# A change to a kernel

A Trainium2 kernel in raw Bass. Each change is traced through the code before it is run; then its result is given, and at the end why.

## The inputs

The reference program's inputs, by name, type and shape:

~~~text
x: float32 [8, 1024, 64]
adj: int32 [1024, 1024]
L0_gnn_W: float32 [64, 64]
L0_gnn_a: float32 [128, 1]
L1_gnn_W_self: float32 [64, 64]
L1_gnn_b_self: float32 [64]
L1_gnn_W_neigh: float32 [64, 64]
L1_gnn_b_neigh: float32 [64]
L1_gnn_ln_gamma: float32 [64]
L1_gnn_ln_beta: float32 [64]
L2_gnn_w0: float32 [1, 1]
L2_gnn_b0: float32 [1]
L2_gnn_wa: float32 [64]
L2_gnn_ba: float32 [64]
L3_gnn_W: float32 [64, 64]
L3_gnn_a: float32 [128, 1]
~~~

## The kernel

This version passes the check below.

~~~python
from contextlib import ExitStack
import concourse.bass as bass
from concourse import mybir
ALU = mybir.AluOpType
ACT = mybir.ActivationFunctionType
F32 = mybir.dt.float32
BF16 = mybir.dt.bfloat16
I32 = mybir.dt.int32
AX_X = mybir.AxisListType.X
P = 128
ATT0, MEAN, CHAN, ATT3 = range(4)
LAYERS = 4
EPS = 1e-5
SLOPE = 0.2
BIG = float(2.0 ** 100)
BIG_E = float(2.0 ** 80)
def build(nc, x_in, adj_in, w_in, out):
    B, N, D = x_in.shape
    T = N // P
    G = D + 2
    V = D + 1
    VQ = 2 * V
    CH = T // 2
    SPLIT = 2
    NR = 6
    with ExitStack() as ctx:
        def sb(name, shape, dt=F32):
            return ctx.enter_context(nc.sbuf_tensor(name, shape, dt))
        def ps(name, shape):
            return ctx.enter_context(nc.psum_tensor(name, shape, F32))
        def sem(name):
            return ctx.enter_context(nc.semaphore(name))
        x = sb("x", [P, B, T, D])
        maskT = sb("maskT", [P, T, N], BF16)
        nmaskT = sb("nmaskT", [P, T, N], BF16)
        deg = sb("deg", [P, T])
        deg1 = sb("deg1", [P, T])
        rdeg = sb("rdeg", [P, T])
        lone = sb("lone", [P, T])
        some = sb("some", [P, T])
        base = sb("base", [P, T, D])
        ones = sb("ones", [P, P])
        ident = sb("ident", [P, P])
        identb = sb("identb", [P, P], BF16)
        onesb = sb("onesb", [P, 1], BF16)
        avg = sb("avg", [P, 1])
        mhalf = sb("mhalf", [P, T])
        mone = sb("mone", [P, 1])
        rows = sb("rows", [1, NR * D + 2])
        par_rows = sb("par_rows", [P, NR * D + 2])
        k0 = sb("k0", [P, 1])
        b0 = sb("b0", [P, 1])
        wnat = [sb(f"wnat{g}", [D, D]) for g in range(2)]
        wtr = [sb(f"wtr{g}", [D, D]) for g in range(2)]
        acol = [sb(f"acol{g}", [D, 2]) for g in range(2)]
        arep = [sb(f"arep{g}", [D, P]) for g in range(2)]
        wext = [sb(f"wext{g}", [P, 2 * G]) for g in range(2)]
        wconv = sb("wconv", [P, 4 * D])
        wstack = [sb(f"wstack{g}", [P, D]) for g in range(2)]
        w1rep = [sb(f"w1rep{g}", [P, P]) for g in range(2)]
        lnsum = sb("lnsum", [P, T])
        cent = sb("cent", [P, T, D])
        sq = sb("sq", [P, T, D])
        var = sb("var", [P, T])
        vare = sb("vare", [P, T])
        rstd = sb("rstd", [P, T])
        h = sb("h", [P, 2, T, D])
        hT = sb("hT", [P, T // 2, P])
        hp = sb("hp", [P, 2, T, G + 2])
        s1bc = sb("s1bc", [P, N])
        hc = sb("hc", [P, 2, T, 2 * D])
        ab = sb("ab", [P, T, D])
        rl = sb("rl", [P, T, D])
        sp = sb("sp", [P, T, D])
        feat = sb("feat", [P, 2, T, D])
        sc = sb("sc", [P, 2, T, D])
        selfp = sb("selfp", [P, 2, T, D])
        smx = sb("smx", [P, P])
        mcol = sb("mcol", [D, 1])
        diag = sb("diag", [D, 2 * D])
        hsum = sb("hsum", [P, 2])
        hm = sb("hm", [P, 2, D])
        s2big = sb("s2big", [P, 2, T])
        z08 = sb("z08", [P, T])
        pre = sb("pre", [P, 4, T])
        ex = sb("ex", [P, 2, 4, T])
        vq = sb("vq", [P, 2, T])
        ee = sb("ee", [P, T, D])
        reach = sb("reach", [P, T, N], BF16)
        C = sb("C", [P, 2, T, N], BF16)
        miss = sb("miss", [P, 2, SPLIT, N], BF16)
        adj = C[:].rearrange("p a t n -> p (a t n)").bitcast(I32).rearrange("p (t n) -> p t n", t=T)
        mask = nmaskT
        top = sb("top", [P, 2, T, VQ])
        rest = sb("rest", [P, 2, T, VQ])
        low = sb("low", [P, 2, T, VQ], BF16)
        num = sb("num", [P, 2, T, VQ])
        den = sb("den", [P, T])
        rden = sb("rden", [P, T, D])
        att = sb("att", [P, T, D])
        em1 = sb("em1", [P, T, D])
        en = sb("en", [P, T, D])
        so = sb("so", [P, T, D])
        conv = sb("conv", [P, T, D])
        sr = sb("sr", [P, T, D])
        osum = sb("osum", [P, T])
        ovar = sb("ovar", [P, T])
        ovare = sb("ovare", [P, T])
        orstd = sb("orstd", [P, T])
        oc, osq = em1, en
        acc = ps("acc", [P, CH, 512])
        tp = ps("tp", [P, 2, 512])
        pj = ps("pj", [P, 2, 512])
        MEANS = P
        MAXIMA = P + D
        DEG = 2 * VQ
        def mask_bank(t):
            return acc[:, t % CH].bitcast(BF16).rearrange("p (j i) -> p j i", i=P)
        names = """x_in0 x_in1 x_in2 w_in row_in const_g ident_g identb_g rows_ps rows_sb wt_ps wt_sb arep_sb wa_ps wa_sb
            mask_nat mask_tr maskT_dve maskT_act acc_free nmask_dve nmask_act deg_ps deg_sb deg1_sb base_sb base2_sb scal_sb
            ln_sum ln_cent ln_sq ln_ss ln_var ln_rstd h_done tr_done hT_done pj_done s1_done hp_done s1bc_done hc_done
            ab_done e1_done ln1_done rl_done feat_done sc1_done sc_done
            self_done smx_done mxt_done mcol_done diag_done mbc_done hm_done s2big_done z08_done pre_done ex_done
            vq_done reach_done c_done miss_done scm_done ee_done chE_done topcopy_done top_done rest_done low_done main_done
            diff_done den_done rden_done att_done filled_done pos_done en_done em1_done
            conv_done conv_relu_done osum_done ocent_done osq_done oss_done ovar_done orstd_done
            onorm_done ogamma_done obeta_done x_done out_done""".split() + [f"adj_in{k}" for k in range(T // 2)]
        S = {n: sem(n) for n in names}
        def item(l, b):
            return B * l + b + 1
        def att_item(l, b):
            return B * (l // 3) + b + 1
        def avg_item(l, b):
            return B * (0, 0, 1, 2)[l] + b + 1
        def tr_item(l, b):
            return B * (0, 1, 1, 2)[l] + b + 1
        def freed(l, b, c):
            return CH * (item(l, b) - 1) + c
        def upper(t):
            return t.bitcast(BF16).rearrange("p t (v two) -> p t v two", two=2)[:, :, :, 1]
        def spread(t, d):
            return t.unsqueeze(2).to_broadcast([P, t.shape[1], d])
        def along(r):
            return r.unsqueeze(1).to_broadcast([P, T, r.shape[1]])
        width = (VQ, D, 2 * D, VQ)
        ATT = (ATT0, ATT3)
        def very_first(it):
            return isinstance(it[1], int) and it == (0, 0)
        def par_row(n):
            return par_rows[:, n * D:(n + 1) * D]
        B_SELF, B_NEIGH, GAMMA, BETA, WA, BA = range(NR)
        def walk(step):
            def walk_layer(l, fori):
                nxt = (lambda b: (l + 1, b)) if l + 1 < LAYERS else (lambda b: None)
                step((l, 2), (l, 1), (l, 0), (l - 1, B - 1) if l else None, 0)
                step((l, 3), (l, 2), (l, 1), (l, 0), 1)
                with fori(2, B - 3, 2) as b:
                    step((l, b + 2), (l, b + 1), (l, b), (l, b - 1), 0)
                    step((l, b + 3), (l, b + 2), (l, b + 1), (l, b), 1)
                step(nxt(0), (l, B - 1), (l, B - 2), (l, B - 3), 0)
                step(nxt(1), nxt(0), (l, B - 1), (l, B - 2), 1)
            return walk_layer
        def run(eng, step):
            walk_layer = walk(step)
            for l in range(LAYERS):
                walk_layer(l, eng.Fori)
            step(None, None, None, (LAYERS - 1, B - 1), 0)
        block = ctx.enter_context(nc.Block())
        @block.sync
        def _(sync):
            xv = x_in.rearrange("b (p t) d -> p b (t d)", t=T)
            xs = x[:].rearrange("p b t d -> p b (t d)")
            sync.dma_start(xs[:, 0:1], xv[:, 0:1]).then_inc(S["x_in0"], 16)
            for g, (w, a) in enumerate(((w_in["L0_gnn_W"], w_in["L0_gnn_a"]), (w_in["L3_gnn_W"], w_in["L3_gnn_a"]))):
                sync.dma_start(wnat[g][:], w).then_inc(S["w_in"], 16)
                for c in range(2):
                    sync.dma_start(acol[g][:, c:c + 1], a[c * D:(c + 1) * D, :]).then_inc(S["w_in"], 16)
            sync.dma_start(xs[:, 1:2], xv[:, 1:2]).then_inc(S["x_in1"], 16)
            for n, name in enumerate(("L1_gnn_b_self", "L1_gnn_b_neigh", "L1_gnn_ln_gamma", "L1_gnn_ln_beta",
                                      "L2_gnn_wa", "L2_gnn_ba")):
                sync.dma_start(rows[0:1, n * D:(n + 1) * D], w_in[name].rearrange("(o d) -> o d", o=1)).then_inc(S["row_in"], 16)
            sync.dma_start(rows[0:1, NR * D:NR * D + 1], w_in["L2_gnn_w0"]).then_inc(S["row_in"], 16)
            sync.dma_start(rows[0:1, NR * D + 1:NR * D + 2],
                           w_in["L2_gnn_b0"].rearrange("(o d) -> o d", o=1)).then_inc(S["row_in"], 16)
            sync.wait_ge(S["const_g"], 1)
            for half in range(2):
                q, o = slice(half * D, half * D + D), half * 2 * D
                sync.dma_start(wconv[q, o:o + D], w_in["L1_gnn_W_self"]).then_inc(S["row_in"], 16)
                sync.dma_start(wconv[q, o + D:o + 2 * D], w_in["L1_gnn_W_neigh"]).then_inc(S["row_in"], 16)
            sync.dma_start(xs[:, 2:B], xv[:, 2:B]).then_inc(S["x_in2"], 16)
            ov = out.rearrange("b (p t) d -> p b (t d)", t=T)
            for b in range(B):
                sync.wait_ge(S["x_done"], item(ATT3, b))
                sync.dma_start(ov[:, b:b + 1], xs[:, b:b + 1]).then_inc(S["out_done"], 16)
            sync.wait_ge(S["out_done"], 16 * B)
        W_IN, ROW_IN = 16 * 6, 16 * 12
        @block.gpsimd
        def _(pool):
            g = nc.gpsimd
            g.memset(ones[:], 1.0)
            g.memset(onesb[:], 1.0)
            g.memset(avg[:], 1.0 / N)
            g.memset(mhalf[:], -0.5)
            g.memset(mone[:], -1.0)
            g.memset(smx[:], 0.0)
            g.memset(wext[0][:], 0.0)
            g.memset(wext[1][:], 0.0)
            g.memset(wconv[:], 0.0)
            g.memset(hp[:, :, :, G:G + 1], 1.0)
            g.memset(ident[:], 0.0).then_inc(S["const_g"], 1)
            pool.wait_ge(S["const_g"], 1)
            g.affine_select(out=ident[:], in_=ident[:], compare_op=ALU.not_equal, fill=1.0, base=0,
                            pattern=[[-1, P]], channel_multiplier=1).then_inc(S["ident_g"], 1)
            pool.wait_ge(S["ident_g"], 1)
            g.tensor_copy(identb[:], ident[:]).then_inc(S["identb_g"], 1)
            def rstd_A(a):
                if not a:
                    return
                pool.wait_ge(S["ln_var"], item(*a))
                g.tensor_tensor(rstd[:], vare[:], mhalf[:], ALU.pow).then_inc(S["ln_rstd"], 1)
            def rstd_F(f):
                if not f or f[0] != MEAN:
                    return
                pool.wait_ge(S["ovar_done"], f[1] + 1)
                g.tensor_tensor(orstd[:], ovare[:], mhalf[:], ALU.pow).then_inc(S["orstd_done"], 1)
            def step(a, b, m, f, half):
                rstd_A(a)
                rstd_F(f)
            rstd_A((0, 0))
            rstd_A((0, 1))
            run(pool, step)
        @block.vector
        def _(dve):
            v = nc.vector
            def sum_A(a):
                if not a:
                    return
                l, b = a
                if l == 0:
                    dve.wait_ge(S[f"x_in{b}" if isinstance(b, int) and b < 2 else "x_in2"], 16)
                else:
                    dve.wait_ge(S["x_done"], item(l - 1, b))
                v.tensor_reduce(lnsum[:], x[:, b], AX_X, ALU.add).then_inc(S["ln_sum"], 1)
            def cent_A(a):
                if not a:
                    return
                dve.wait_ge(S["ln_sum"], item(*a))
                v.scalar_tensor_tensor(out=cent[:], in0=spread(lnsum[:], D), scalar=-1.0 / D, in1=x[:, a[1]],
                                       op0=ALU.mult, op1=ALU.add).then_inc(S["ln_cent"], 1)
            def var_A(a):
                if not a:
                    return
                dve.wait_ge(S["ln_sq"], item(*a))
                v.tensor_reduce(var[:], sq[:], AX_X, ALU.add).then_inc(S["ln_ss"], 1)
                dve.wait_ge(S["ln_ss"], item(*a))
                v.tensor_scalar(vare[:], var[:], EPS, None, ALU.add).then_inc(S["ln_var"], 1)
            def h_A(a, par):
                if not a:
                    return
                dve.wait_ge(S["ln_rstd"], item(*a))
                v.scalar_tensor_tensor(out=h[:, par], in0=cent[:], scalar=0.0, in1=spread(rstd[:], D),
                                       op0=ALU.max, op1=ALU.mult).then_inc(S["h_done"], 1)
            def feat_A(a, par):
                if not a or a[0] != CHAN:
                    return
                n = a[1] + 1
                dve.wait_ge(S["ln1_done"], n)
                v.tensor_tensor(feat[:, par], rl[:], sp[:], ALU.add).then_inc(S["feat_done"], 1)
                dve.wait_ge(S["feat_done"], n)
                v.tensor_tensor(sc[:, par], feat[:, par], along(par_row(WA)), ALU.mult).then_inc(S["sc1_done"], 1)
                dve.wait_ge(S["sc1_done"], n)
                v.tensor_tensor(sc[:, par], sc[:, par], along(par_row(BA)), ALU.add).then_inc(S["sc_done"], 1)
            def max_B(b, par):
                if not b or b[0] == MEAN:
                    return
                if b[0] in ATT:
                    s2 = hp[:, par, :, 1]
                    dve.wait_ge(S["hp_done"], att_item(*b))
                    v.tensor_scalar(s2big[:, par], s2, BIG, None, ALU.mult).then_inc(S["s2big_done"], 1)
                    v.tensor_reduce(smx[:, 0:1], s2, AX_X, ALU.max).then_inc(S["smx_done"], 1)
                else:
                    dve.wait_ge(S["sc_done"], b[1] + 1)
                    v.tensor_reduce(smx[:, 0:D], sc[:, par].rearrange("p t d -> p d t"), AX_X, ALU.max)\
                        .then_inc(S["smx_done"], 1)
            def diag_B(b):
                if not b or b[0] == MEAN:
                    return
                r = D if b[0] == CHAN else 1
                n = avg_item(*b)
                dve.wait_ge(S["mxt_done"], n)
                v.tensor_reduce(mcol[0:r], pj[0:r, 1, 0:P], AX_X, ALU.max).then_inc(S["mcol_done"], 1)
                if b[0] == CHAN:
                    v.tensor_scalar(diag[:, 0:D], ident[0:D, 0:D], pj[0:D, 0, 0:1], None, ALU.mult)
                    dve.wait_ge(S["mcol_done"], n)
                    v.tensor_scalar(diag[:, D:2 * D], ident[0:D, 0:D], mcol[:], None, ALU.mult).then_inc(S["diag_done"], 1)
            def shift_B(b, par):
                if not b or b[0] == MEAN:
                    return
                dve.wait_ge(S["mbc_done"], avg_item(*b))
                if b[0] in ATT:
                    s1, s2 = hp[:, par, :, 0], hp[:, par, :, 1]
                    top_s = pj[:, 1, MAXIMA:MAXIMA + 1]
                    v.tensor_scalar(z08[:], s1, top_s, 1.0 - SLOPE, ALU.add, ALU.mult).then_inc(S["z08_done"], 1)
                    v.tensor_scalar(pre[:, 0], s2, top_s, 0.5, ALU.subtract, ALU.mult)
                    v.tensor_scalar(pre[:, 1], s2, top_s, SLOPE, ALU.subtract, ALU.mult)
                    dve.wait_ge(S["z08_done"], att_item(*b))
                    v.tensor_scalar(pre[:, 2], z08[:], 0.0, None, ALU.min)
                    v.tensor_scalar(pre[:, 3], z08[:], -1.0, 0.0, ALU.mult, ALU.min).then_inc(S["pre_done"], 1)
                else:
                    v.tensor_tensor(sc[:, par], sc[:, par], along(pj[:, 1, MAXIMA:MAXIMA + D]), ALU.subtract)\
                        .then_inc(S["scm_done"], 1)
            def hm_B(b, f, par):
                if not b or b[0] == MEAN:
                    return
                if f and f[0] != MEAN:
                    dve.wait_ge(S["filled_done"], avg_item(*f))
                scale = 1.0 / N if b[0] in ATT else 1.0
                v.tensor_scalar(hm[:, par], pj[:, 1, MEANS:MEANS + D], scale, None, ALU.mult).then_inc(S["hm_done"], 1)
            def cmp_B(b, par, j0, j1):
                if not b or b[0] not in ATT:
                    return
                for j in range(j0, j1):
                    dve.wait_ge(S["reach_done"], T * (att_item(*b) - 1) + j + 1)
                    v.tensor_tensor(C[:, par, j], reach[:, j], maskT[:, j], ALU.min).then_inc(S["c_done"], 1)
            def miss_B(b, par, j):
                if not b or b[0] not in ATT:
                    return
                dve.wait_ge(S["c_done"], T * (att_item(*b) - 1) + j + 1)
                v.tensor_tensor(miss[:, par, j], C[:, par, j], nmaskT[:, j], ALU.add).then_inc(S["miss_done"], 1)
            def self_B(b, f, par):
                if not b or b[0] != MEAN:
                    return
                dve.wait_ge(S["hc_done"], b[1] + 1)
                if f and f[0] == MEAN:
                    dve.wait_ge(S["conv_done"], f[1] + 1)
                v.tensor_tensor(selfp[:, par], hc[:, par, :, 0:D], base[:], ALU.add).then_inc(S["self_done"], 1)
            def top_B(b, par):
                if not b or b[0] == MEAN:
                    return
                if b[0] in ATT:
                    n = att_item(*b)
                    dve.wait_ge(S["ex_done"], n)
                    v.scalar_tensor_tensor(out=vq[:, 0], in0=ex[:, par, 0], scalar=BIG, in1=ex[:, par, 0],
                                           op0=ALU.mult, op1=ALU.mult)
                    v.tensor_scalar(vq[:, 1], ex[:, par, 1], BIG, None, ALU.mult).then_inc(S["vq_done"], 1)
                    dve.wait_ge(S["vq_done"], n)
                    h1 = hp[:, par, :, 2:2 + V]
                    v.tensor_tensor(top[:, par, :, 0:V], h1, spread(vq[:, 0], V), ALU.mult)
                    v.tensor_tensor(top[:, par, :, V:VQ], h1, spread(vq[:, 1], V), ALU.mult).then_inc(S["top_done"], 1)
                else:
                    dve.wait_ge(S["chE_done"], b[1] + 1)
                    v.tensor_tensor(top[:, par, :, 0:D], top[:, par, :, D:2 * D], feat[:, par], ALU.mult)\
                        .then_inc(S["top_done"], 1)
            def rest_B(b, par):
                if not b:
                    return
                w = width[b[0]]
                if b[0] == MEAN:
                    dve.wait_ge(S["topcopy_done"], b[1] + 1)
                else:
                    dve.wait_ge(S["top_done"], avg_item(*b))
                v.tensor_tensor(rest[:, par, :, 0:w], top[:, par, :, 0:w], upper(top[:, par])[:, :, 0:w],
                                ALU.subtract).then_inc(S["rest_done"], 1)
            def low_B(b, par):
                if not b:
                    return
                w = width[b[0]]
                dve.wait_ge(S["rest_done"], item(*b))
                v.tensor_tensor(low[:, par, :, 0:w], rest[:, par, :, 0:w], upper(rest[:, par])[:, :, 0:w],
                                ALU.subtract).then_inc(S["low_done"], 1)
            def diff_F(f, par):
                if not f:
                    return
                dve.wait_ge(S["acc_free"], freed(*f, CH))
                if f[0] in ATT:
                    v.tensor_tensor(num[:, par, :, 0:V], num[:, par, :, 0:V], num[:, par, :, V:VQ], ALU.subtract)\
                        .then_inc(S["diff_done"], 1)
                if f[0] == MEAN:
                    v.tensor_tensor(conv[:], num[:, par, :, 0:D], selfp[:, par], ALU.add).then_inc(S["conv_done"], 1)
            def fill(f, par):
                v.copy_predicated(num[:, par, :, 0:D], spread(lone[:].bitcast(I32), D), along(hm[:, par]))\
                    .then_inc(S["filled_done"], 1)
            def rden_F(f, par):
                if not f:
                    return
                if f[0] in ATT:
                    n = att_item(*f)
                    dve.wait_ge(S["diff_done"], n)
                    v.tensor_tensor(den[:], num[:, par, :, D], lone[:], ALU.add).then_inc(S["den_done"], 1)
                    fill(f, par)
                    dve.wait_ge(S["den_done"], n)
                    v.reciprocal(rden[:, :, 0], den[:]).then_inc(S["rden_done"], 1)
                if f[0] == CHAN:
                    v.reciprocal(rden[:], num[:, par, :, D:2 * D]).then_inc(S["rden_done"], 1)
                    fill(f, par)
                if f[0] == MEAN:
                    dve.wait_ge(S["conv_relu_done"], f[1] + 1)
                    v.tensor_reduce(osum[:], sr[:], AX_X, ALU.add).then_inc(S["osum_done"], 1)
            def att_F(f, par):
                if not f:
                    return
                if f[0] != MEAN:
                    r = spread(rden[:, :, 0], D) if f[0] in ATT else rden[:]
                    dve.wait_ge(S["rden_done"], avg_item(*f))
                    dve.wait_ge(S["filled_done"], avg_item(*f))
                    v.tensor_tensor(att[:], num[:, par, :, 0:D], r, ALU.mult).then_inc(S["att_done"], 1)
                if f[0] == MEAN:
                    dve.wait_ge(S["osum_done"], f[1] + 1)
                    v.scalar_tensor_tensor(out=oc[:], in0=spread(osum[:], D), scalar=-1.0 / D, in1=sr[:],
                                           op0=ALU.mult, op1=ALU.add).then_inc(S["ocent_done"], 1)
            def ovar_F(f):
                if f and f[0] == MEAN:
                    dve.wait_ge(S["osq_done"], f[1] + 1)
                    v.tensor_reduce(ovar[:], osq[:], AX_X, ALU.add).then_inc(S["oss_done"], 1)
                    dve.wait_ge(S["oss_done"], f[1] + 1)
                    v.tensor_scalar(ovare[:], ovar[:], EPS, None, ALU.add).then_inc(S["ovar_done"], 1)
            def pos_F(f):
                if f and f[0] == ATT0:
                    dve.wait_ge(S["att_done"], avg_item(*f))
                    v.scalar_tensor_tensor(out=so[:], in0=att[:], scalar=0.0, in1=x[:, f[1]], op0=ALU.max, op1=ALU.add)\
                        .then_inc(S["pos_done"], 1)
            def scale_F(f):
                if f and f[0] == MEAN:
                    n = f[1] + 1
                    dve.wait_ge(S["orstd_done"], n)
                    v.tensor_tensor(oc[:], oc[:], spread(orstd[:], D), ALU.mult).then_inc(S["onorm_done"], 1)
                    dve.wait_ge(S["onorm_done"], n)
                    v.tensor_tensor(oc[:], oc[:], along(par_row(GAMMA)), ALU.mult).then_inc(S["ogamma_done"], 1)
            def beta_F(f):
                if f and f[0] == MEAN:
                    dve.wait_ge(S["ogamma_done"], f[1] + 1)
                    v.tensor_tensor(oc[:], oc[:], along(par_row(BETA)), ALU.add).then_inc(S["obeta_done"], 1)
            def x_F(f):
                if not f:
                    return
                l, b = f
                xb = x[:, b]
                if l == ATT0:
                    dve.wait_ge(S["pos_done"], b + 1)
                    dve.wait_ge(S["em1_done"], b + 1)
                    v.scalar_tensor_tensor(out=xb, in0=em1[:], scalar=0.0, in1=so[:], op0=ALU.min, op1=ALU.add)\
                        .then_inc(S["x_done"], 1)
                if l == MEAN:
                    dve.wait_ge(S["obeta_done"], b + 1)
                    v.tensor_tensor(xb, oc[:], xb, ALU.add).then_inc(S["x_done"], 1)
                if l == CHAN:
                    dve.wait_ge(S["att_done"], avg_item(l, b))
                    v.tensor_tensor(xb, att[:], xb, ALU.add).then_inc(S["x_done"], 1)
                if l == ATT3:
                    dve.wait_ge(S["att_done"], avg_item(l, b))
                    v.scalar_tensor_tensor(out=xb, in0=att[:], scalar=0.0, in1=xb, op0=ALU.max, op1=ALU.add)\
                        .then_inc(S["x_done"], 1)
            def step(a, b, m, f, half):
                other = 1 - half
                max_B(b, other)
                sum_A(a)
                diff_F(f, other)
                cent_A(a)
                cmp_B(b, other, 0, 1)
                rden_F(f, other)
                diag_B(b)
                cmp_B(b, other, 1, 2)
                miss_B(b, other, 0)
                att_F(f, other)
                var_A(a)
                cmp_B(b, other, 2, 3)
                miss_B(b, other, 1)
                shift_B(b, other)
                self_B(b, f, other)
                ovar_F(f)
                if b and b[0] == MEAN:
                    rest_B(b, other)
                pos_F(f)
                hm_B(b, f, other)
                cmp_B(b, other, 3, 4)
                h_A(a, half)
                if b and b[0] == MEAN:
                    low_B(b, other)
                scale_F(f)
                top_B(b, other)
                cmp_B(b, other, 4, 5)
                beta_F(f)
                if b and b[0] != MEAN:
                    rest_B(b, other)
                cmp_B(b, other, 5, 6)
                x_F(f)
                if b and b[0] != MEAN:
                    low_B(b, other)
                cmp_B(b, other, 6, T)
                feat_A(a, half)
            for g in range(2):
                dve.wait_ge(S["w_in"], W_IN)
                v.tensor_copy(arep[g][:], acol[g][:, 0:1].to_broadcast([D, P])).then_inc(S["arep_sb"], 1)
            for g in range(2):
                dve.wait_ge(S["wt_ps"], g + 1)
                v.tensor_copy(wtr[g][:], acc[0:D, g, 0:D]).then_inc(S["wt_sb"], 1)
            dve.wait_ge(S["const_g"], 1)
            sum_A((0, 0))
            cent_A((0, 0))
            for g in range(2):
                dve.wait_ge(S["wa_ps"], g + 1)
                for half in range(2):
                    q, o = slice(half * D, half * D + D), half * G
                    v.tensor_copy(wext[g][q, o:o + 2], acc[0:D, g, 128:130])
                    v.tensor_copy(w1rep[g][q], acc[0:D, g, 256:256 + P])
                    v.tensor_copy(wstack[g][q], wnat[g][:] if g == 0 else wtr[g][:])
                    last = v.tensor_copy(wext[g][q, o + 2:o + G], wnat[g][:] if g == 0 else wtr[g][:])
                last.then_inc(S["wa_sb"], 1)
            var_A((0, 0))
            h_A((0, 0), 0)
            sum_A((0, 1))
            cent_A((0, 1))
            def mask_part(t):
                dve.wait_ge(S[f"adj_in{t // 2}"], 16)
                v.tensor_scalar(mask[:, t], adj[:, t], 0.0, None, ALU.is_gt).then_inc(S["mask_nat"], 1)
            def maskT_part(t):
                dve.wait_ge(S["mask_tr"], t + 1)
                v.tensor_copy(maskT[:, :, t * P:(t + 1) * P], mask_bank(t)).then_inc(S["maskT_dve"], 1)
            mask_part(0)
            mask_part(1)
            maskT_part(0)
            dve.wait_ge(S["rows_ps"], 1)
            v.tensor_copy(par_rows[:], acc[:, 2, 0:NR * D + 2]).then_inc(S["rows_sb"], 1)
            dve.wait_ge(S["rows_sb"], 1)
            v.tensor_scalar(k0[:], par_rows[:, NR * D:NR * D + 1], 0.7071067811865476, None, ALU.mult)
            v.tensor_copy(b0[:], par_rows[:, NR * D + 1:NR * D + 2]).then_inc(S["scal_sb"], 1)
            var_A((0, 1))
            max_B((0, 0), 0)
            maskT_part(1)
            mask_part(2)
            mask_part(3)
            diag_B((0, 0))
            h_A((0, 1), 1)
            maskT_part(2)
            mask_part(4)
            shift_B((0, 0), 0)
            hm_B((0, 0), None, 0)
            mask_part(5)
            maskT_part(4)
            top_B((0, 0), 0)
            mask_part(6)
            mask_part(7)
            maskT_part(5)
            rest_B((0, 0), 0)
            maskT_part(6)
            low_B((0, 0), 0)
            dve.wait_ge(S["maskT_act"], 2)
            dve.wait_ge(S["maskT_dve"], T - 2)
            for t in range(T - 2):
                v.tensor_scalar(nmaskT[:, t], maskT[:, t], -1.0, None, ALU.mult).then_inc(S["nmask_dve"], 1)
            cmp_B((0, 0), 0, 0, T)
            dve.wait_ge(S["nmask_act"], 2)
            dve.wait_ge(S["nmask_dve"], T - 2)
            for j in range(SPLIT):
                miss_B((0, 0), 0, j)
            dve.wait_ge(S["deg_ps"], 1)
            v.tensor_copy(deg[:], acc[:, CH - 1, DEG:DEG + T]).then_inc(S["deg_sb"], 1)
            dve.wait_ge(S["deg_sb"], 1)
            v.tensor_scalar(lone[:], deg[:], 0.0, None, ALU.is_equal)
            v.tensor_scalar(some[:], deg[:], 0.0, None, ALU.is_gt)
            v.tensor_scalar(deg1[:], deg[:], 1.0, None, ALU.max).then_inc(S["deg1_sb"], 1)
            dve.wait_ge(S["deg1_sb"], 1)
            v.reciprocal(rdeg[:], deg1[:])
            v.tensor_tensor(base[:], along(par_row(B_NEIGH)), spread(some[:], D), ALU.mult).then_inc(S["base_sb"], 1)
            dve.wait_ge(S["base_sb"], 1)
            v.tensor_tensor(base[:], base[:], along(par_row(B_SELF)), ALU.add).then_inc(S["base2_sb"], 1)
            dve.wait_ge(S["base2_sb"], 1)
            run(dve, step)
        @block.scalar
        def _(act):
            s = nc.scalar
            def sq_A(a):
                if a:
                    act.wait_ge(S["ln_cent"], item(*a))
                    s.activation(sq[:], cent[:], ACT.Square, scale=float(D) ** -0.5).then_inc(S["ln_sq"], 1)
            def hT_A(a, par):
                if a and a[0] != CHAN:
                    act.wait_ge(S["tr_done"], tr_item(*a))
                    s.activation(hT[:].rearrange("p k n -> p (k n)"), tp[:, 0], ACT.Copy,
                                 accum_out=hsum[:, par:par + 1]).then_inc(S["hT_done"], 1)
            def hp_A(a, par):
                if not a or a[0] == CHAN:
                    return
                act.wait_ge(S["pj_done"], tr_item(*a))
                g, o = (2 * D, hc[:, par]) if a[0] == MEAN else (G, hp[:, par, :, 0:G])
                s.activation(o.rearrange("p (k t) g -> p k t g", k=2),
                             pj[:, :, 0:T // 2 * g].rearrange("p k (t g) -> p k t g", g=g), ACT.Copy)\
                    .then_inc(S["hc_done" if a[0] == MEAN else "hp_done"], 1)
            def s1_A(a):
                if a and a[0] in ATT:
                    if not very_first(a):
                        act.wait_ge(S["reach_done"], T * (att_item(*a) - 1))
                    act.wait_ge(S["s1_done"], att_item(*a))
                    s.activation(s1bc[:].rearrange("p (t k n) -> p k t n", k=2, n=P),
                                 tp[:].rearrange("p k (t n) -> p k t n", n=P), ACT.Copy).then_inc(S["s1bc_done"], 1)
            def soft_A(a, par):
                if not a or a[0] != CHAN:
                    return
                n = a[1] + 1
                act.wait_ge(S["h_done"], item(*a))
                s.activation(ab[:], h[:, par], ACT.Abs, scale=k0[:], bias=b0[:]).then_inc(S["ab_done"], 1)
                s.activation(rl[:], h[:, par], ACT.Relu, scale=k0[:], bias=b0[:]).then_inc(S["rl_done"], 1)
                act.wait_ge(S["ab_done"], n)
                s.activation(sp[:], ab[:], ACT.Exp, scale=-1.0).then_inc(S["e1_done"], 1)
                act.wait_ge(S["e1_done"], n)
                s.activation(sp[:], sp[:], ACT.Ln, bias=1.0).then_inc(S["ln1_done"], 1)
            def top_B(b, par):
                if b and b[0] == MEAN:
                    act.wait_ge(S["hc_done"], b[1] + 1)
                    s.activation(top[:, par, :, 0:D], hc[:, par, :, D:2 * D], ACT.Copy).then_inc(S["topcopy_done"], 1)
            def ex_B(b, par):
                if b and b[0] in ATT:
                    act.wait_ge(S["pre_done"], att_item(*b))
                    s.activation(ex[:, par], pre[:], ACT.Exp).then_inc(S["ex_done"], 1)
            def reach_B(b, par, j0, j1):
                if not b or b[0] not in ATT:
                    return
                n = att_item(*b)
                if j0 == 0:
                    act.wait_ge(S["s2big_done"], n)
                    act.wait_ge(S["s1bc_done"], n)
                for j in range(j0, j1):
                    s.activation(reach[:, j], s1bc[:], ACT.Relu, scale=BIG, bias=s2big[:, par, j:j + 1])\
                        .then_inc(S["reach_done"], 1)
            def ee_B(b, par):
                if b and b[0] == CHAN:
                    act.wait_ge(S["scm_done"], b[1] + 1)
                    s.activation(ee[:], sc[:, par], ACT.Exp, scale=0.5).then_inc(S["ee_done"], 1)
                    act.wait_ge(S["ee_done"], b[1] + 1)
                    s.activation(top[:, par, :, D:2 * D], ee[:], ACT.Square, scale=BIG_E ** 0.5).then_inc(S["chE_done"], 1)
            def evac_M(m, par, c):
                if not m:
                    return
                l = m[0]
                act.wait_ge(S["main_done"], CH * (item(*m) - 1) + c + 1)
                for t in range(2 * c, 2 * c + 2):
                    o = t % 2 * VQ
                    if l in ATT:
                        s.activation(num[:, par, t, 0:V], acc[:, c, o:o + V], ACT.Copy, scale=ex[:, par, 2, t:t + 1])
                        last = s.activation(num[:, par, t, V:VQ], acc[:, c, o + V:o + VQ], ACT.Copy,
                                            scale=ex[:, par, 3, t:t + 1])
                    if l == MEAN:
                        last = s.activation(num[:, par, t, 0:D], acc[:, c, o:o + D], ACT.Copy, scale=rdeg[:, t:t + 1])
                    if l == CHAN:
                        s.activation(num[:, par, t, 0:D], acc[:, c, o:o + D], ACT.Copy)
                        last = s.activation(num[:, par, t, D:2 * D], acc[:, c, o + D:o + 2 * D], ACT.Identity,
                                            bias=lone[:, t:t + 1])
                last.then_inc(S["acc_free"], 1)
            def relu_F(f):
                if f and f[0] == MEAN:
                    act.wait_ge(S["conv_done"], f[1] + 1)
                    s.activation(sr[:], conv[:], ACT.Relu).then_inc(S["conv_relu_done"], 1)
            def sq_F(f):
                if f and f[0] == MEAN:
                    act.wait_ge(S["ocent_done"], f[1] + 1)
                    s.activation(osq[:], oc[:], ACT.Square, scale=float(D) ** -0.5).then_inc(S["osq_done"], 1)
            def elu_F(f):
                if f and f[0] == ATT0:
                    act.wait_ge(S["att_done"], avg_item(*f))
                    s.activation(en[:], att[:], ACT.Exp).then_inc(S["en_done"], 1)
                    act.wait_ge(S["en_done"], f[1] + 1)
                    s.activation(em1[:], en[:], ACT.Identity, bias=mone[:]).then_inc(S["em1_done"], 1)
            def step(a, b, m, f, half):
                other = 1 - half
                reach_B(b, other, 0, 1)
                top_B(b, other)
                relu_F(f)
                sq_A(a)
                reach_B(b, other, 1, 3)
                evac_M(m, half, 0)
                sq_F(f)
                ee_B(b, other)
                reach_B(b, other, 3, 4)
                ex_B(b, other)
                elu_F(f)
                evac_M(m, half, 1)
                if m and m[0] == MEAN:
                    evac_M(m, half, 2)
                    evac_M(m, half, 3)
                reach_B(b, other, 4, 5)
                hT_A(a, half)
                reach_B(b, other, 5, 7)
                if m and m[0] != MEAN:
                    evac_M(m, half, 2)
                hp_A(a, half)
                reach_B(b, other, 7, T)
                s1_A(a)
                soft_A(a, half)
                if m and m[0] != MEAN:
                    evac_M(m, half, 3)
            def maskT_part(t):
                act.wait_ge(S["mask_tr"], t + 1)
                s.activation(maskT[:, :, t * P:(t + 1) * P], mask_bank(t), ACT.Copy).then_inc(S["maskT_act"], 1)
            av = adj_in.rearrange("(p t) n -> p t n", t=T)
            for t in range(0, T, 2):
                act.dma_start(adj[:, t:t + 2], av[:, t:t + 2]).then_inc(S[f"adj_in{t // 2}"], 16)
            sq_A((0, 0))
            hT_A((0, 0), 0)
            hp_A((0, 0), 0)
            sq_A((0, 1))
            s1_A((0, 0))
            reach_B((0, 0), 0, 0, 1)
            ex_B((0, 0), 0)
            hT_A((0, 1), 1)
            maskT_part(3)
            reach_B((0, 0), 0, 1, 3)
            hp_A((0, 1), 1)
            reach_B((0, 0), 0, 3, 6)
            maskT_part(7)
            reach_B((0, 0), 0, 6, T)
            act.wait_ge(S["maskT_act"], 2)
            act.wait_ge(S["maskT_dve"], T - 2)
            for t in range(T - 2, T):
                s.activation(nmaskT[:, t], maskT[:, t], ACT.Copy, scale=-1.0).then_inc(S["nmask_act"], 1)
            s1_A((0, 1))
            run(act, step)
        @block.tensor
        def _(pe):
            mm = nc.tensor.matmul
            def tr_A(a, par):
                if not a or a[0] == CHAN:
                    return
                if not very_first(a):
                    pe.wait_ge(S["s1bc_done"], B if a[0] == MEAN else att_item(*a) - 1)
                pe.wait_ge(S["h_done"], item(*a))
                for t in range(T // 2):
                    last = nc.tensor.transpose(tp[:, 0, t * P:(t + 1) * P],
                                               h[:, par, 2 * t:2 * t + 2].rearrange("p t d -> p (t d)"), ident[:])
                last.then_inc(S["tr_done"], 1)
            def proj_A(a, b):
                if not a or a[0] == CHAN:
                    return
                if b and b[0] != MEAN:
                    pe.wait_ge(S["hm_done"], avg_item(*b))
                if b and b[0] == MEAN:
                    pe.wait_ge(S["hc_done"], b[1] + 1)
                w = wconv if a[0] == MEAN else wext[a[0] // 3]
                g = 4 * D if a[0] == MEAN else 2 * G
                pe.wait_ge(S["hT_done"], tr_item(*a))
                for t in range(T // 2):
                    o = t % 2 * g
                    last = mm(pj[:, t // 2, o:o + g], hT[:, t], w[:, 0:g], start=True, stop=True)
                last.then_inc(S["pj_done"], 1)
            def s1_A(a):
                if a and a[0] in ATT:
                    for k in range(2):
                        q = slice(k * D, k * D + D)
                        last = mm(tp[:, k], w1rep[a[0] // 3][q], hT[q].rearrange("p t n -> p (t n)"), start=True, stop=True)
                    last.then_inc(S["s1_done"], 1)
            def mxt_B(b, par):
                if not b or b[0] == MEAN:
                    return
                pe.wait_ge(S["smx_done"], avg_item(*b))
                last = nc.tensor.transpose(pj[:, 1, 0:P], smx[:], ident[:])
                if b[0] == CHAN:
                    for t in range(T):
                        last = mm(pj[0:D, 0, 0:1], feat[:, par, t], avg[:], start=(t == 0), stop=(t == T - 1))
                last.then_inc(S["mxt_done"], 1)
            def mbc_B(b, par):
                if not b or b[0] == MEAN:
                    return
                if b[0] == CHAN:
                    pe.wait_ge(S["diag_done"], b[1] + 1)
                    last = mm(pj[:, 1, MEANS:MEANS + 2 * D], ones[0:D], diag[:], start=True, stop=True)
                else:
                    pe.wait_ge(S["mcol_done"], avg_item(*b))
                    mm(pj[:, 1, MAXIMA:MAXIMA + 1], ones[0:1], mcol[0:1], start=True, stop=True)
                    last = mm(pj[:, 1, MEANS:MEANS + D], hsum[:, par:par + 1].to_broadcast([P, P]), wstack[b[0] // 3][:],
                              start=True, stop=True)
                last.then_inc(S["mbc_done"], 1)
            def main_M(m, par, i):
                if not m:
                    return
                l = m[0]
                c, w, o = i // 2, width[l], i % 2 * VQ
                if i == 0:
                    pe.wait_ge(S["low_done"], item(*m))
                if i % 2 == 0 and not very_first(m):
                    pe.wait_ge(S["acc_free"], freed(*m, c + 1 - CH))
                if i == T - 2 and very_first(m):
                    pe.wait_ge(S["deg_sb"], 1)
                cuts = (upper(top[:, par]), upper(rest[:, par]), low[:, par])
                rowt = slice(i * P, (i + 1) * P)
                if l in ATT:
                    for j in [*range(SPLIT, T), *range(SPLIT)]:
                        if i == 0:
                            pe.wait_ge(S["c_done"], T * (att_item(*m) - 1) + j + 1)
                        wj = V if j < SPLIT else VQ
                        for s_ in range(3):
                            mm(acc[:, c, o:o + wj], C[:, par, j, rowt], cuts[s_][:, j, 0:wj],
                               start=(j == SPLIT and s_ == 0), stop=False)
                    if i == 0:
                        pe.wait_ge(S["miss_done"], SPLIT * att_item(*m))
                        if very_first(m):
                            pe.wait_ge(S["nmask_dve"], T - 2)
                            pe.wait_ge(S["nmask_act"], 2)
                    for j in range(T):
                        lhs = miss[:, par, j, rowt] if j < SPLIT else nmaskT[:, j, rowt]
                        for s_ in range(3):
                            last = mm(acc[:, c, o + V:o + VQ], lhs, cuts[s_][:, j, V:VQ],
                                      start=False, stop=(j == T - 1 and s_ == 2))
                else:
                    for j in range(T):
                        for s_ in range(3):
                            last = mm(acc[:, c, o:o + w], maskT[:, j, rowt], cuts[s_][:, j, 0:w],
                                      start=(j == 0 and s_ == 0), stop=(j == T - 1 and s_ == 2))
                if i % 2 == 1:
                    last.then_inc(S["main_done"], 1)
            def step(a, b, m, f, half):
                other = 1 - half
                wide = m and m[0] in ATT
                main_M(m, half, 0)
                main_M(m, half, 1)
                if wide:
                    mxt_B(b, other)
                main_M(m, half, 2)
                if wide:
                    mbc_B(b, other)
                main_M(m, half, 3)
                if not wide:
                    mxt_B(b, other)
                main_M(m, half, 4)
                if wide:
                    tr_A(a, half)
                main_M(m, half, 5)
                if not wide:
                    mbc_B(b, other)
                if wide:
                    proj_A(a, b)
                main_M(m, half, 6)
                if wide:
                    s1_A(a)
                main_M(m, half, 7)
                if not wide:
                    tr_A(a, half)
                    proj_A(a, b)
                    s1_A(a)
            pe.wait_ge(S["identb_g"], 1)
            pe.wait_ge(S["w_in"], W_IN)
            for g in range(2):
                nc.tensor.transpose(acc[0:D, g, 0:D], wnat[g][:], ident[0:D, 0:D]).then_inc(S["wt_ps"], 1)
            pe.wait_ge(S["arep_sb"], 2)
            for g in range(2):
                pe.wait_ge(S["wt_sb"], g + 1)
                w = wtr[g] if g == 0 else wnat[g]
                mm(acc[0:D, g, 128:130], w[:], acol[g][:], start=True, stop=True)
                mm(acc[0:D, g, 256:256 + P], w[:], arep[g][:], start=True, stop=True).then_inc(S["wa_ps"], 1)
            pe.wait_ge(S["wa_sb"], 2)
            def mask_tr(t):
                pe.wait_ge(S["mask_nat"], t + 1)
                if t == 2:
                    pe.wait_ge(S["rows_sb"], 1)
                if t >= CH:
                    if t == T - 1:
                        pe.wait_ge(S["maskT_act"], 1)
                    else:
                        pe.wait_ge(S["maskT_dve"], t - CH + 1)
                for j in range(T):
                    last = nc.tensor.transpose(acc[:, t % CH].bitcast(BF16)[:, j * P:(j + 1) * P],
                                               mask[:, t].rearrange("p (q j) -> p j q", j=T)[:, j], identb[:])
                last.then_inc(S["mask_tr"], 1)
            tr_A((0, 0), 0)
            proj_A((0, 0), None)
            s1_A((0, 0))
            mask_tr(0)
            mask_tr(1)
            pe.wait_ge(S["row_in"], ROW_IN)
            mm(acc[:, 2, 0:NR * D + 2], ones[0:1, :], rows[:], start=True, stop=True).then_inc(S["rows_ps"], 1)
            mxt_B((0, 0), 0)
            mbc_B((0, 0), 0)
            mask_tr(2)
            mask_tr(3)
            tr_A((0, 1), 1)
            mask_tr(4)
            proj_A((0, 1), (0, 0))
            mask_tr(5)
            s1_A((0, 1))
            mask_tr(6)
            mask_tr(7)
            pe.wait_ge(S["maskT_act"], 2)
            pe.wait_ge(S["maskT_dve"], T - 2)
            for i in range(T):
                for j in range(T):
                    last = mm(acc[:, CH - 1, DEG + i:DEG + i + 1], maskT[:, j, i * P:(i + 1) * P], onesb[:],
                              start=(j == 0), stop=(j == T - 1))
            last.then_inc(S["deg_ps"], 1)
            run(pe, step)
_WEIGHTS = ['L0_gnn_W', 'L0_gnn_a', 'L1_gnn_W_self', 'L1_gnn_b_self', 'L1_gnn_W_neigh', 'L1_gnn_b_neigh',
            'L1_gnn_ln_gamma', 'L1_gnn_ln_beta', 'L2_gnn_w0', 'L2_gnn_b0', 'L2_gnn_wa', 'L2_gnn_ba',
            'L3_gnn_W', 'L3_gnn_a']
def kernel(**inputs):
    import numpy as _np
    import concourse.bacc as _bacc
    from concourse import mybir as _mybir
    from concourse.bass_utils import run_bass_kernel_spmd as _run
    nc = _bacc.Bacc("TRN2", target_bir_lowering=False, num_devices=1)
    arrays, aps = {}, {}
    for name in ['x', 'adj'] + _WEIGHTS:
        a = _np.ascontiguousarray(inputs[name])
        arrays[f"in_{name}"] = a
        aps[name] = nc.dram_tensor(f"in_{name}", a.shape, _mybir.dt.from_np(a.dtype), kind="ExternalInput").ap()
    o = nc.dram_tensor("out_x", inputs['x'].shape, _mybir.dt.float32, kind="ExternalOutput").ap()
    build(nc, aps['x'], aps['adj'], {n: aps[n] for n in _WEIGHTS}, o)
    r = _run(nc, [arrays], core_ids=[0])
    return r.results[0]["out_x"]
~~~

## The check

Each version is built for the chip and then run in the instruction-level simulator with its race detector on. The run must end, and the outputs must be finite and agree with the reference within bounds. A version can fail by a data race, a semaphore race, a deadlock, NaN or inf, wrong values, a read of memory that it has not written, or a refusal by the build. The simulator fills memory that was never written with NaN and refuses most reads of bytes that still belong to an earlier tile. The race detector takes semaphore waits and drains, with what follows from them, as order. Queue order serves between TensorE's matmuls and transposes, except in the row-tile case below; on another engine it does not order a compute instruction's write after an earlier compute instruction's read, whatever the distance. It also counts as data races, when nothing orders them, two engines on one PSUM bank and 32-partition quadrant, reads included; two matmuls from different row tiles of one tiling mode into one bank and quadrant; and two Pool instructions in which different Q7 cores both read or both write the same 16 partitions, the cores being counted from each operand's start partition. A wait on an engine's compute instruction covers its earlier compute instructions. Most reads of SBUF or PSUM bytes last written under another tensor's name are refused, padding included.

## Change 1, to the kernel above

~~~diff
--- before.py
+++ after.py
@@ -171,10 +171,6 @@
             xv = x_in.rearrange("b (p t) d -> p b (t d)", t=T)
             xs = x[:].rearrange("p b t d -> p b (t d)")
             sync.dma_start(xs[:, 0:1], xv[:, 0:1]).then_inc(S["x_in0"], 16)
-            for g, (w, a) in enumerate(((w_in["L0_gnn_W"], w_in["L0_gnn_a"]), (w_in["L3_gnn_W"], w_in["L3_gnn_a"]))):
-                sync.dma_start(wnat[g][:], w).then_inc(S["w_in"], 16)
-                for c in range(2):
-                    sync.dma_start(acol[g][:, c:c + 1], a[c * D:(c + 1) * D, :]).then_inc(S["w_in"], 16)
             sync.dma_start(xs[:, 1:2], xv[:, 1:2]).then_inc(S["x_in1"], 16)
             for n, name in enumerate(("L1_gnn_b_self", "L1_gnn_b_neigh", "L1_gnn_ln_gamma", "L1_gnn_ln_beta",
                                       "L2_gnn_wa", "L2_gnn_ba")):
@@ -452,42 +448,61 @@
                         .then_inc(S["x_done"], 1)
             def step(a, b, m, f, half):
                 other = 1 - half
+                to_mean, to_chan = b and b[0] == MEAN, b and b[0] == CHAN
                 max_B(b, other)
                 sum_A(a)
                 diff_F(f, other)
                 cent_A(a)
+                if to_mean:
+                    self_B(b, f, other)
                 cmp_B(b, other, 0, 1)
-                rden_F(f, other)
+                if not to_chan:
+                    rden_F(f, other)
                 diag_B(b)
                 cmp_B(b, other, 1, 2)
                 miss_B(b, other, 0)
-                att_F(f, other)
+                if not to_chan:
+                    att_F(f, other)
                 var_A(a)
                 cmp_B(b, other, 2, 3)
                 miss_B(b, other, 1)
                 shift_B(b, other)
-                self_B(b, f, other)
-                ovar_F(f)
-                if b and b[0] == MEAN:
+                if not to_chan:
+                    ovar_F(f)
+                if to_mean:
                     rest_B(b, other)
-                pos_F(f)
-                hm_B(b, f, other)
+                if not to_chan:
+                    pos_F(f)
+                    hm_B(b, f, other)
                 cmp_B(b, other, 3, 4)
                 h_A(a, half)
-                if b and b[0] == MEAN:
+                if to_mean:
                     low_B(b, other)
-                scale_F(f)
+                if not to_chan:
+                    scale_F(f)
                 top_B(b, other)
                 cmp_B(b, other, 4, 5)
-                beta_F(f)
-                if b and b[0] != MEAN:
+                if not to_chan:
+                    beta_F(f)
+                if not to_mean:
                     rest_B(b, other)
                 cmp_B(b, other, 5, 6)
-                x_F(f)
-                if b and b[0] != MEAN:
+                if not to_chan:
+                    x_F(f)
+                if not to_mean:
                     low_B(b, other)
                 cmp_B(b, other, 6, T)
-                feat_A(a, half)
+                if to_chan:
+                    rden_F(f, other)
+                    att_F(f, other)
+                    hm_B(b, f, other)
+                    feat_A(a, half)
+                    ovar_F(f)
+                    scale_F(f)
+                    beta_F(f)
+                    x_F(f)
+                else:
+                    feat_A(a, half)
             for g in range(2):
                 dve.wait_ge(S["w_in"], W_IN)
                 v.tensor_copy(arep[g][:], acol[g][:, 0:1].to_broadcast([D, P])).then_inc(S["arep_sb"], 1)
@@ -632,6 +647,8 @@
                 if not m:
                     return
                 l = m[0]
+                if c == 0 and (l == CHAN or l == ATT3 and isinstance(m[1], int) and m[1] < 2):
+                    act.wait_ge(S["x_done"], item(*m) - 2)
                 act.wait_ge(S["main_done"], CH * (item(*m) - 1) + c + 1)
                 for t in range(2 * c, 2 * c + 2):
                     o = t % 2 * VQ
@@ -663,8 +680,8 @@
             def step(a, b, m, f, half):
                 other = 1 - half
                 reach_B(b, other, 0, 1)
+                relu_F(f)
                 top_B(b, other)
-                relu_F(f)
                 sq_A(a)
                 reach_B(b, other, 1, 3)
                 evac_M(m, half, 0)
@@ -692,6 +709,10 @@
                 act.wait_ge(S["mask_tr"], t + 1)
                 s.activation(maskT[:, :, t * P:(t + 1) * P], mask_bank(t), ACT.Copy).then_inc(S["maskT_act"], 1)
             av = adj_in.rearrange("(p t) n -> p t n", t=T)
+            for g, (w, a) in enumerate(((w_in["L0_gnn_W"], w_in["L0_gnn_a"]), (w_in["L3_gnn_W"], w_in["L3_gnn_a"]))):
+                act.dma_start(wnat[g][:], w).then_inc(S["w_in"], 16)
+                for c in range(2):
+                    act.dma_start(acol[g][:, c:c + 1], a[c * D:(c + 1) * D, :]).then_inc(S["w_in"], 16)
             for t in range(0, T, 2):
                 act.dma_start(adj[:, t:t + 2], av[:, t:t + 2]).then_inc(S[f"adj_in{t // 2}"], 16)
             sq_A((0, 0))
~~~

### Trace

1. The diff, hunk by hunk.
   - Sync queue: six loads into `wnat[g]` and `acol[g]`, each adding 16 to `w_in`, are removed.
   - Vector `step`: `to_mean` and `to_chan` are added. `self_B` moves up behind `cent_A`. With `b` in CHAN, the functions `rden_F`, `att_F`, `hm_B`, `ovar_F`, `scale_F`, `beta_F`, `x_F` move behind `low_B`, with `feat_A` among them; `pos_F` is dropped there.
   - Scalar `evac_M`: a wait on `x_done` is added at `c == 0` for CHAN and for the first two ATT3 items.
   - Scalar `step`: `relu_F` is now ahead of `top_B`.
   - Scalar preamble: the six weight loads appear ahead of the adjacency loads.

2. Weight loads. Do `w_in` waits still stand for all six? `W_IN` is 16 * 6 = 96, and six loads of 16 reach exactly 96, all issued on the scalar queue. Nothing in that queue waits ahead of them. The Trainium skill says a plain load may be issued from SP or ACT alike and that only the full increment means landed data; both waiters (`dve.wait_ge(S["w_in"], W_IN)` and the TensorE one) ask for the full 96. The bytes and names are unchanged. Closed.

3. `self_B` moved up. For `b=(1,5)`, `f=(1,3)`: `diff_F` writes `conv` and reads `selfp[:, other]`, then adds to `conv_done`. `self_B` waits `hc_done >= 6`, produced by `hp_A` in the scalar step before, then `conv_done >= 4`, produced by the `diff_F` just issued, then writes `selfp[:, other]`. The write after read is covered by that `conv_done` wait. For `b=(1,0)`, `f=(0,B-2)`, the `conv_done` wait is skipped, but no earlier `diff_F` has read `selfp`. Closed by the wait on `conv_done`.

4. `relu_F` ahead of `top_B` on the scalar queue. `relu_F` waits `conv_done`, issued by `diff_F`, which needs `acc_free` of `f`, from the evacuations one step earlier on the same scalar queue. `sr` was read by `att_F` one vector step earlier, and the `conv_done` wait covers that read. `top_B` waits `hc_done`, which is from the earlier step. No circle here.

5. Vector order at `to_chan`, ordinary CHAN trip, `b=(2,5)`, `f=(2,3)`. `rden_F` and `att_F` come behind `low_B`; `fill` reads `hm[:, other]`, then `hm_B` waits `filled_done` and overwrites it from `pj` bank 1. Can the next `mxt_B` overwrite `pj` while `hm_B` reads? `mxt_B` waits `smx_done` of the next `b`, added by `max_B` in the following vector step, issued behind `hm_B`; that wait covers the engine's earlier instructions. Closed.

6. `x_F` last in the step: does the next `att_F` write `att` with its previous reader unordered? In the next step `cent_A` waits `ln_sum` for a `sum_A` issued behind `x_F`, so its completion covers `x_F`. `a` exists in every such step, `(3,0)` included. Closed. `feat_A` writes `feat[:, half]`, whose last vector reader `top_B` was followed by `rest_B`'s wait on `top_done`; that also closes.

7. The transition from MEAN to CHAN. From `walk`, the final step of layer 1 is `step(nxt(1), nxt(0), (l, B - 1), (l, B - 2), 1)`: `a=(2,1)`, `b=(2,0)`, `m=(1,B-1)`, `f=(1,B-2)`. Here `to_chan` is true while `f` is MEAN, so the MEAN tail is among the delayed functions. Question: does any scalar instruction ahead of `ee_B` wait on that delayed tail?

8. Vector queue in that step: `max_B`, `sum_A`, `diff_F` (adds to `conv_done`, now B-1), `cent_A`, `diag_B`, `var_A`, `shift_B` (adds to `scm_done`, now 1), `h_A`, then `top_B`. For CHAN that is `dve.wait_ge(S["chE_done"], b[1] + 1)`, a wait for 1. Behind it stand `rest_B`, `low_B`, `rden_F`, and only then `att_F`, which for MEAN writes `oc` and adds to `ocent_done`.

9. Scalar queue in the same step: `relu_F` passes at `conv_done >= B-1`; `top_B` does nothing for CHAN; `sq_A` passes after `cent_A`. `evac_M(m, half, 0)` has `l == MEAN`, so the new `x_done` wait is not taken; `main_done` comes from TensorE's `main_M` on `(1,B-1)`, whose `low_done` was met one vector step earlier. Next is `sq_F(f)`: `act.wait_ge(S["ocent_done"], f[1] + 1)`, a wait for B-1. Only behind that is `ee_B(b)`, the sole place that adds to `chE_done`.

10. Counts. `ocent_done` has one increment per MEAN item finished as `f`: items 0 to B-3, so B-2, when this step begins. With B = 8 that is 6, and `sq_F` waits for 7. The seventh is in vector `att_F`, behind `top_B`. `chE_done` is 0, since no CHAN item has yet passed `ee_B`. Vector waits for `chE_done` 1; scalar waits for `ocent_done` 7. Each increment stands behind the other queue's blocked wait. The Trainium skill gives ScalarE and VectorE strict FIFO queues, so neither can pass its wait.

11. Can another engine supply either? `chE_done` is added only in scalar `ee_B`, `ocent_done` only in vector `att_F`. Neither Pool nor TensorE touches them. The circle depends on no timing.

12. The `evac_M` wait: for `m=(2,0)`, `item` is 2B+1, so `x_done >= 2B-1`, that is, through `(1,B-2)`. That step is never reached.

13. Weighing: the weight loads, the moved `self_B`, the `relu_F` swap and the ordinary CHAN trip all close. In the last step of layer 1, vector `top_B` and scalar `sq_F` wait on each other on every schedule, and no race was found ahead of it. The forecast is a deadlock at the entry to layer 2.

Verdict before the run: it deadlocks (chance of passing: 3 in 100).

### Result

The version deadlocked.

~~~text
DeadlockException: Deadlock detected!
simulate(): machine quiescent with 33 timeline(s) still parked — deadlock:
  core 0 I-1060: parked on SemWait { wait: SyncWait { sync_type: semaphore, id: 166, ant_name: Some("chE_done"), wait_mode: sem_ge_imm, wait_value: Some(1), wait_reg: None }, receive_overhead_ns: 7 }
  core 0 I-165: parked on SemWait { wait: SyncWait { sync_type: semaphore, id: 186, ant_name: Some("ovar_done"), wait_mode: sem_ge_imm, wait_value: Some(7), wait_reg: None }, receive_overhead_ns: 35 }
[cut]
~~~

## Trying a fix

Steps 8 to 10 found this fault: I-1060 is vector `top_B` wanting `chE_done` 1, and I-165, wanting `ovar_done` 7, is Pool's `rstd_F` starved behind it. The cut list likely holds `sq_F`. A repair must let `ee_B` precede `sq_F`, keeping the delayed tail.

~~~diff
--- before.py
+++ after.py
@@ -686,6 +686,6 @@
                 reach_B(b, other, 1, 3)
                 evac_M(m, half, 0)
+                ee_B(b, other)
                 sq_F(f)
-                ee_B(b, other)
                 reach_B(b, other, 3, 4)
                 ex_B(b, other)
~~~

`ee_B` needs only `scm_done` from `shift_B`, ahead of vector `top_B`; its `mbc_done` needs TensorE work whose `acc_free` counts belong to the previous item. So `chE_done` arrives, vector reaches `att_F`, and `sq_F` follows. Both functions act only in the two steps with CHAN `b` and MEAN `f`; other steps keep their order. `feat_A` waits on `soft_A`, itself behind `sq_F`, but `att_F` precedes `feat_A`. The remaining risk is a race in the steps never reached. Chance of passing: 88 in 100.

The patched version passed the check.

The run confirms that the circle is gone and that no race hid behind it in this check; the patched version was not run on a chip. The swap cures the fault and keeps every line of the change; in the two mixed steps `sq_F` now waits behind `ee_B`. Putting a MEAN `rden_F` and `att_F` back ahead of vector `top_B` would also break the circle; `att_F` alone would not, since it waits for the `osum_done` that `rden_F` adds. "Both functions act only in the two steps" holds only for the two together.

## Why change 1 failed

Two in-order queues deadlock when each waits for an increment that stands behind the other's wait. That ScalarE and VectorE queues are strict FIFO comes from the Trainium skill's PSUM page; the waits come from the code. Before the change, vector `step` called `att_F` ahead of `top_B` whatever the layers of `b` and `f`, so `sq_F` could safely precede `ee_B`. A chip would therefore hang too (not run).

The trace in hindsight. The forecast of a deadlock was right. Steps 7 to 10 decided it, and they hold: they found the mixed step and set the two waits against each other. The trace took B = 8 as an example; Pool's wait for `ovar_done` 7 fits it, since that step has `f[1]` = B - 2 = 6. The trace named no second fault, and the run showed none: the patched version keeps the moved loads, the new `evac_M` wait, the `relu_F` swap and the delayed vector tail.

To carry over. When part of one pipeline stage is moved behind another stage's wait under a test on one item's layer, run the steps where the two items are in different layers, and check whether another engine's FIFO queue needs the moved increment before it can supply the one waited for.
